# A change to a kernel

A Trainium2 kernel in raw Bass. Each change is traced through the code before it is run; then its result is given, and at the end why.

## The inputs

From the reference program:

~~~python
kernel_name = 'mk_vit_tower_postln_d1_tok_img256_r4_6442ec'
~~~

The reference program's inputs, by name, type and shape:

~~~text
x: float32 [32, 1, 224, 224]
L0_tok_W: float32 [64, 49]
L0_tok_b: float32 [64]
L0_tok_pos: float32 [1, 1024, 64]
L0_attn_Wq: float32 [64, 64]
L0_attn_bq: float32 [64]
L0_attn_Wk: float32 [64, 64]
L0_attn_bk: float32 [64]
L0_attn_Wv: float32 [64, 64]
L0_attn_bv: float32 [64]
L0_attn_Wo: float32 [64, 64]
L0_attn_bo: float32 [64]
L0_ffn_gate_w: float32 [64, 8]
L0_ffn_gate_b: float32 [8]
L0_ffn_w1: float32 [8, 64, 256]
L0_ffn_b1: float32 [8, 256]
L0_ffn_w2: float32 [8, 256, 64]
L0_ffn_b2: float32 [8, 64]
~~~

## The kernel

This version passes the check below. Parts that the changes do not touch are left out, as marked.

~~~python
from contextlib import ExitStack
import numpy as np
import concourse.bass as bass
from concourse import mybir
F32 = mybir.dt.float32
F32R = mybir.dt.float32r
BF16 = mybir.dt.bfloat16
U32 = mybir.dt.uint32
ALU = mybir.AluOpType
ACT = mybir.ActivationFunctionType
AX = mybir.AxisListType
NB = 32
S = 1024
D = 64
PATCH = 49
P = 128
NT = S // P
T = NB * S
E = 8
FF = 256
CAP = -(-5 * T // (4 * E))
EPS = 1e-5
FAR = float(1 << 20)
FMAX = 3.4028235e38
ROW = D + 2
KTOK = D + 1 + PATCH
KA = D + 1
CG = D + E
GH = CG + 2
GP = D - 1 + GH
GT = CG + 1
HALF = 512
QT = HALF // P
HB = FF // P
W1C = FF + 1
W2C = HB * D + HB
UNIT = 256
UT = UNIT // P
PAIRS = 2
CT = PAIRS * UT
REGION = T + UNIT
DUMMY = E * REGION
SLOTS = DUMMY + UNIT
BIG = float(1 << 19)
PACK = 1 << 19
NC = (NB * S // UNIT + E) // 4
HOST = [*range(6, NB + 1)]
INSIDE = len(HOST)
def image_of(c):
    if c < INSIDE:
        return (HOST[c] - 3) // 2 * 2
    for n in (NB - 4, NB - 2):
        if c < n - 1:
            return n
    return NB - 1
IMAGE = [image_of(c) for c in range(NC)]
TABLES = sorted(set(IMAGE))
TAKEN = [4 * IMAGE.count(n) for n in TABLES]
STARTS = [sum(TAKEN[:i]) for i in range(len(TABLES))]
UNITS = sum(TAKEN)
LEFT = max(TAKEN)
LAST = IMAGE.index(NB - 1)
NBUF = 5
NOUT = 4
WIDE = (P, P, 1, E, E, NT, E, E * E, LEFT, E, E + 1)
DEEP = (KTOK, D, D, D, E, 1, KA)
def build(nc, x, posT, wqk, wide, deep, w, out):
    slots = nc.dram_tensor("slots", (SLOTS, ROW), F32, kind="Internal").ap()
    with ExitStack() as ctx:
        def sb(name, shape, dt=F32):
            return ctx.enter_context(nc.sbuf_tensor(name, shape, dt))
        def ps(name, shape):
            return ctx.enter_context(nc.psum_tensor(name, shape, F32))
        def sem(name):
            return ctx.enter_context(nc.semaphore(name))
        def views(tile, widths):
            at, parts = 0, []
            for w in widths:
                parts.append(tile[:, at:at + w])
                at += w
            return parts
# ... lines 82 to 98 left out
        w_px = sb("w_px", [KTOK, GP])
        w_j = sb("w_j", [P, GT])
        free = sb("free", [P, UT, ROW])
        xt = sb("xt", [P, 3, S])
        hi = [sb(f"hi{i}", [P, S], F32R) for i in range(3)]
        lo = [sb(f"lo{i}", [P, S], F32R) for i in range(3)]
        hx = [sb(f"hx{i}", [P, S], F32R) for i in range(3)]
        lx = [sb(f"lx{i}", [P, S], F32R) for i in range(3)]
        sh = [sb(f"sh{i}", [P, HALF], F32R) for i in range(2)]
        ones_r = sb("ones_r", [P, P], F32R)
        mx = sb("mx", [P, 2, P])
        pT = [sb(f"pT{i}", [P, S]) for i in range(4)]
        vv = sb("vv", [P, 2, NT, D])
        hh = sb("hh", [P, 2, NT, GH])
        uu = sb("uu", [P, S])
        rs = sb("rs", [P, NT])
        kz = sb("kz", [P, NT])
        mk = sb("mk", [P, NT])
        rm = sb("rm", [P, NT])
        tt = sb("tt", [P, NT, CG])
        uc = sb("uc", [P, NT, CG])
        sq = sb("sq", [P, NT, D])
        vs = sb("vs", [P, NT])
        ve = sb("ve", [P, NT])
        rstd = sb("rstd", [P, NT])
        lg = sb("lg", [P, NT, E])
        lb = sb("lb", [P, NT, E])
        lm = sb("lm", [P, NT])
        ld = sb("ld", [P, NT, E])
# ... lines 128 to 159 left out
        tab = sb("tab", [P, UNITS], U32)
        b_w = sb("b_w", [P, NBUF, PAIRS, 2, W1C + W2C])
        b_in = sb("b_in", [P, NBUF, 2, CT, ROW])
        b_x = sb("b_x", [P, CT, 2 * D])
        b_xT = sb("b_xT", [P, PAIRS, UNIT])
        b_h = sb("b_h", [P, HB, 2, PAIRS, UNIT])
        b_yT = sb("b_yT", [P, PAIRS, UNIT])
        b_eps = sb("b_eps", [P, 1])
        b_p = sb("b_p", [P, NT, D])
        b_fin = sb("b_fin", [P, NT, D], mybir.dt.uint8)
        b_pos = sb("b_pos", [P, NT, D])
        b_neg = sb("b_neg", [P, NT, D])
        b_n = sb("b_n", [P, NT, D])
        b_u = sb("b_u", [P, NT, D])
        b_mu = sb("b_mu", [P, NT])
        b_mm = sb("b_mm", [P, NT])
        b_c = sb("b_c", [P, NT, D])
        b_sq = sb("b_sq", [P, NT, D])
        b_vs = sb("b_vs", [P, NT])
        b_sd = sb("b_sd", [P, NT])
        sd = sb("sd", [P, NT])
        b_rs = sb("b_rs", [P, NT])
        b_o = sb("b_o", [P, NOUT, NT, D])
        b_ix = sb("b_ix", [P, NOUT, NT], U32)
        p_misc = ps("p_misc", [P, 2, HALF])
        p_sm = ps("p_sm", [P, 2, HALF])
        p_st = ps("p_st", [P, 2, HALF])
        p_u = ps("p_u", [P, 2, HALF])
        def flat(t):
            return t[:, :, :].rearrange("p a b -> p (a b)")
        def tiles(t, w):
            return t[:, :, 0:4 * w].rearrange("p a (t c) -> p a t c", c=w)
        def four(ap):
            return ap.rearrange("p (a t) c -> p a t c", a=2)
        def per_token(ap, n):
            return ap.unsqueeze(2).broadcast_to([P, NT, n])
        def per_column_e(ap, n):
            return ap.unsqueeze(1).broadcast_to([P, n, E])
        def per_column(ap, n):
            return ap.unsqueeze(1).broadcast_to([P, NT, n])
        def unit_rows(at):
            return slots[bass.ds(at, UNIT), :].rearrange("(p j) w -> p j w", j=UT)
        out_rows = out.rearrange("b s d -> (b s) d")
        turned = tiles(p_misc, GT)
        p_pos = p_sm[:, 1, 0:NT * E].rearrange("p (j e) -> p j e", e=E)
        p_cnt = p_sm[:, 1, NT * E:NT * E + E]
        def banks(c):
            if c < INSIDE:
                return p_misc[:, 0, :], (p_misc, p_misc), p_misc[:, 0, :]
            return p_st[:, 0, :], (p_misc, p_u), p_sm[:, 0, :]
        def back_place(c):
            return p_misc[:, 1, :] if c < INSIDE and HOST[c] < NB else p_st[:, 1, :]
        def turned_back(c):
            return back_place(c).rearrange("p (j u d) -> p u j d", j=CT, d=D)
# ... lines 214 to 251 left out
        prob_ready = sem("prob_ready")
        c_loaded = [sem(f"c_loaded{i}") for i in range(NBUF)]
        b_x_ready = sem("b_x_ready")
        b_t_done = sem("b_t_done")
        b_xT_ready = sem("b_xT_ready")
        b_h_done = sem("b_h_done")
        b_relu = sem("b_relu")
        b_y_done = sem("b_y_done")
        b_yT_ready = sem("b_yT_ready")
        b_back_done = sem("b_back_done")
        b_p_ready = sem("b_p_ready")
        b_clip_ready = sem("b_clip_ready")
        b_n_ready = sem("b_n_ready")
        b_num_ready = sem("b_num_ready")
        b_u_ready = sem("b_u_ready")
        b_mu_ready = sem("b_mu_ready")
        b_mm_ready = sem("b_mm_ready")
        b_c_ready = sem("b_c_ready")
        b_sq_ready = sem("b_sq_ready")
        b_vs_ready = sem("b_vs_ready")
        b_sd_ready = sem("b_sd_ready")
        b_rs_ready = sem("b_rs_ready")
        b_o_ready = sem("b_o_ready")
        b_scattered = [sem(f"b_scattered{i}") for i in range(NOUT)]
        set_link = sem("set_link")
        pool_step = sem("pool_step")
        last_sd_ready = sem("last_sd_ready")
        last_rows_ready = sem("last_rows_ready")
        POOL_SET = 2
        GS = 13
        NW = 4
        def of_parity(n, p, per):
            return (per // 2) * n + per - (per // 2) * p
        def run_windows(step, rounds):
            for b in range(-2, NB + 2):
                step(b, b % 6, lambda k: (b + k) // 3, lambda k: 0 <= b + k < NB)
            rounds()
        def chunk_of(b):
            return HOST.index(b) if b in HOST else None
        def max_place(n, j):
            return p_st if isinstance(n, int) and n == 0 and j % 2 else p_sm
        def projected(n, r):
            return p_u if n == 0 and r == 0 else p_misc
        def after(eng, s, value):
            if not isinstance(value, int) or value > 0:
                eng.wait_ge(s, value)
        def wait_apart(eng, s, value):
            if not isinstance(value, int):
                value = eng.lower_val(value)
                eng.wait_ge(w_loaded, 16 * NW)
            if not isinstance(value, int) or value > 0:
                eng.wait_ge(s, value)
        PS = 2
        block = ctx.enter_context(nc.Block())
        @block.sync
        def _(sp):
            sp.dma_start(xt[KA:KTOK, 0, :], x[0, :, :]).then_inc(x_loaded[0], 16)
            for dst, src in ((c_deep[:, :], deep), (w_qk[:, :], wqk),
                             (xt[0:D, :, :], posT.unsqueeze(1).broadcast_to([D, 3, S])), (c_wide[:, :], wide)):
                sp.dma_start(dst, src).then_inc(w_loaded, 16)
            for n in (1, 2):
                sp.dma_start(xt[KA:KTOK, n, :], x[n, :, :]).then_inc(x_loaded[n], 16)
            def store_free_rows():
                sp.wait_ge(pool_set, POOL_SET)
                for e in range(E + 1):
                    sp.dma_start(unit_rows(e * REGION), free[:, :, :]).then_inc(free_stored, 16)
            def load_patches(n):
                sp.wait_ge(v_done, 2 * n - 4)
                sp.wait_ge(w_loaded, 16 * NW)
                sp.dma_start(xt[KA:KTOK, n % 3, :], x[n, :, :]).then_inc(x_loaded[n % 3], 16)
            def load_chunk(c):
                r = c % NBUF
                sp.wait_ge(table_ready, TABLES.index(IMAGE[c]) + 1)
                at, e = [], []
                for u in range(2 * PAIRS):
                    named = sp.value_load(tab[0:1, 2 * PAIRS * c + u:2 * PAIRS * c + u + 1], min_val=0,
                                          max_val=PACK * (E - 1) + DUMMY)
                    at.append((named & (PACK - 1)).with_bounds(min_val=0, max_val=DUMMY))
                    e.append((named >> 19).with_bounds(min_val=0, max_val=E - 1))
                if c == 0:
                    sp.wait_ge(free_stored, 16 * (E + 1))
                for p in range(2):
                    sp.wait_ge(scattered[p], 16 * NT * ((IMAGE[c] + 2 - p) // 2))
                if c >= NBUF:
                    sp.wait_ge(b_u_ready, c - NBUF + 1)
                    sp.wait_ge(b_yT_ready, c - NBUF + 1)
                for k in range(2 * PAIRS):
                    v, u = k // 2, k % 2
                    t = slice(v * UT, (v + 1) * UT)
                    sp.dma_start(b_in[:, r, u, t, :], unit_rows(at[k])).then_inc(c_loaded[r], 16)
                    sp.dma_start(b_w[:, r, v, u, :], w[bass.ds(e[k], 1), :, :].rearrange("a k f -> (a k) f"))\
                        .then_inc(c_loaded[r], 16)
            def step(b, c, third, has):
                par = c % 2
                if b == 2:
                    store_free_rows()
                if has(2):
                    n, t = b + 2, (b + 2) % 3
                    sp.wait_ge(hi_ready, n + 1)
                    if n >= 3:
                        sp.wait_ge(st_done, NT * (n - 2))
                    for dst, src in ((hx[t][0:D, :], hi[t][D:P, :]), (hx[t][D:P, :], hi[t][0:D, :])):
                        sp.dma_start(dst.bitcast(F32), src.bitcast(F32)).then_inc(spread_hi[t], 16)
                    sp.wait_ge(lo_ready, n + 1)
                    for dst, src in ((lx[t][0:D, :], lo[t][D:P, :]), (lx[t][D:P, HALF:S], lo[t][0:D, HALF:S])):
                        sp.dma_start(dst.bitcast(F32), src.bitcast(F32)).then_inc(spread_lo[t], 16)
                if chunk_of(b + 1) is not None:
                    load_chunk(chunk_of(b + 1))
                if has(3) and has(0):
                    load_patches(b + 3)
            def rounds():
                for c in range(INSIDE, NC):
                    load_chunk(c)
            run_windows(step, rounds)
            for r in range(NOUT):
                missing = 16 * UT if r == (NC - 1) % NOUT else 0
                sp.wait_ge(b_scattered[r], 16 * NT * len(range(r, NC, NOUT)) - missing)
        @block.tensor
        def _(pe):
            pe.wait_ge(w_loaded, 16 * NW)
            pe.wait_ge(setup_v, 1)
            pe.matmul(p_misc[0:D, 0, 0:D], w_v[:, :], w_oTp[:, :], start=True, stop=True)
# ... lines 374 to 428 left out
            def max_turn(n, p):
                wait_apart(pe, max_done, NT * n + NT)
                pe.transpose(p_sm[:, 0, 0:P], mx[:, p, :], c_id[:, :]).then_inc(mt_done, 1)
# ... lines 432 to 471 left out
            def rows_turn(c):
                r = c % NBUF
                pe.wait_ge(c_loaded[r], 64 * PAIRS * (c // NBUF + 1))
                pe.wait_ge(b_x_ready, c + 1)
                if c < INSIDE:
# ... lines 477 to 484 left out
            def turn_back(c):
                place = back_place(c)
                pe.wait_ge(b_yT_ready, c + 1)
                if c >= 1:
                    pe.wait_ge(b_p_ready, c)
                for j in range(CT):
                    last = pe.transpose(place[:, j * P:(j + 1) * P], b_yT[:, j // UT, j % UT * P:(j % UT + 1) * P], c_id[:, :])
                last.then_inc(b_back_done, 1)
# ... lines 493 to 528 left out
            def positions(n):
# ... lines 530 to 540 left out
                pe.matmul(p_pos, strict16[:, :], per_column(ohs[:, :], E), start=False, stop=True)\
                    .then_inc(pos_done, 1)
            def step(b, c, third, has):
                par = c % 2
                q = 1 - par
                if has(0):
                    max_turn(b, par)
                if has(-2):
                    positions(b - 2)
                if b == -1:
                    project(0, q, 0, True)
                if has(2):
                    qk_product(b + 2, par)
                m, back = chunk_of(b), chunk_of(b - 1)
                for k in range(NT):
                    if has(0):
                        scores(b, k)
                    if has(1):
                        max_scores(b + 1, k)
                    if has(-1):
                        if k == 0:
                            weighted_sum(b - 1, q, 3)
                        if k == 1:
                            turn_sums(b - 1, has(2))
                    if k == 2 and has(0):
                        weighted_sum(b, par, 0)
                    if m is not None and k == 2:
                        rows_turn(m)
                    if back is not None and b <= NB and k == 2:
                        pe.wait_ge(t_ready, min(b, NB))
                        turn_back(back)
                    if has(1) and (k == 6 or k == 3 and b >= 0):
                        project(b + 1, q, k // 6, has(2))
                    if m is not None and k in (4, 5):
                        up(m, k - 4)
                    if m is not None and k == 7:
                        down(m)
                    if has(0):
                        if k in (4, 5):
                            weighted_sum(b, par, 1, (k - 4,))
                        if k == 7:
                            weighted_sum(b, par, 2)
            def rounds():
                rows_turn(INSIDE)
                for c in range(INSIDE, NC):
                    up(c, 0)
                    if c == INSIDE:
                        pe.wait_ge(exp_done, NT * NB)
                    turn_back(c - 1)
                    up(c, 1)
                    if c + 1 < NC:
                        rows_turn(c + 1)
                    down(c)
                turn_back(NC - 1)
            run_windows(step, rounds)
        @block.scalar
        def _(act):
# ... lines 598 to 601 left out
            def qk_high(n):
                act.wait_ge(qk_done, n + 1)
                if n >= 3:
                    act.wait_ge(st_done, NT * (n - 2))
                act.activation(hi[n % 3][:, :], flat(p_misc), ACT.Copy).then_inc(hi_ready, 1)
            def v_copy(n, p, r):
                act.wait_ge(v_done, 2 * n + r + 1)
# ... lines 609 to 613 left out
                act.activation(vv[:, p, t, 0:D - 1].rearrange("p (a t) c -> p a t c", a=2),
                               pv[:, :, :, 0:D - 1], ACT.Copy)
                act.activation(hh[:, p, t, :].rearrange("p (a t) c -> p a t c", a=2),
                               pv[:, :, :, D - 1:GP], ACT.Copy).then_inc(v_ready, 1)
            def exponent(n, k):
                act.wait_ge(st_done, NT * n + k + 1)
                after(act, pv_done, 4 * n + k // 2 - 1)
                act.activation(pT[k % 4][:, :], flat(p_st), ACT.Exp).then_inc(exp_done, 1)
            def u_copy(n):
                act.wait_ge(pv_done, 4 * n + 4)
                after(act, turn_done, n)
                act.activation(uu[:, :], flat(p_u), ACT.Copy).then_inc(u_ready, 1)
            def square(n):
                act.wait_ge(uc_ready, n + 1)
                after(act, vs_ready, n)
                act.activation(sq[:, :, :], uc[:, :, 0:D], ACT.Square).then_inc(sq_ready, 1)
            def last_deviation():
                act.wait_ge(vs_ready, NB)
                act.activation(sd[:, :], vs[:, :], ACT.Sqrt, bias=b_eps[:, 0:1], scale=1.0 / D)\
                    .then_inc(last_sd_ready, 1)
            def gate_exp(n):
                act.wait_ge(gap_ready, n + 1)
                after(act, prob_ready, n)
                act.activation(ex[:, :, :], ld[:, :, :], ACT.Exp).then_inc(ex_ready, 1)
            def rows_beside(c):
                r = c % NBUF
                act.wait_ge(c_loaded[r], 64 * PAIRS * (c // NBUF + 1))
                if c >= 1:
                    act.wait_ge(b_t_done, c)
                act.activation(b_x[:, :, :].rearrange("p j (u d) -> p u j d", d=D), b_in[:, r, :, :, 0:D], ACT.Copy)\
                    .then_inc(b_x_ready, 1)
            def xT_copy(c):
                act.wait_ge(b_t_done, c + 1)
                if c >= 1:
                    act.wait_ge(b_h_done, 2 * PAIRS * HB * c)
                act.activation(b_xT[:, :, :].rearrange("p v r -> p (v r)"), banks(c)[0], ACT.Copy)\
                    .then_inc(b_xT_ready, 1)
            def rectify(c, f):
                r, place = c % NBUF, banks(c)[1][f]
                if c >= 1:
                    act.wait_ge(b_y_done, c)
# ... lines 655 to 658 left out
                                       bias=b_w[:, r, v, u, W1C + HB * D + f:W1C + HB * D + f + 1]).then_inc(b_relu, 1)
            def sums_copy(c):
                r = c % NBUF
                act.wait_ge(b_y_done, c + 1)
                if c >= 1:
                    act.wait_ge(b_back_done, c)
                for v in range(PAIRS):
                    for u in range(2):
                        h = slice(u * D, (u + 1) * D)
                        last = act.activation(b_yT[h, v, :], banks(c)[2][h, v * UNIT:(v + 1) * UNIT], ACT.Identity,
                                              bias=b_w[h, r, v, u, FF:W1C])
                last.then_inc(b_yT_ready, 1)
            def squares(c):
                act.wait_ge(b_c_ready, c + 1)
                if c >= 1:
                    act.wait_ge(b_vs_ready, c)
                act.activation(b_sq[:, :, :], b_c[:, :, :], ACT.Square).then_inc(b_sq_ready, 1)
            def deviation(c):
                act.wait_ge(b_vs_ready, c + 1)
                if c >= 1:
                    act.wait_ge(b_rs_ready, c)
                act.activation(b_sd[:, :], b_vs[:, :], ACT.Sqrt, bias=b_eps[:, 0:1], scale=1.0 / D)\
                    .then_inc(b_sd_ready, 1)
            def step(b, c, third, has):
                par = c % 2
                q = 1 - par
                m, back, done = chunk_of(b), chunk_of(b - 1), chunk_of(b - 2)
                if has(2):
                    qk_high(b + 2)
                if m is not None:
                    rows_beside(m)
                for k in range(NT):
                    if k == 1 and has(-1):
                        u_copy(b - 1)
                    if done is not None and b <= NB and k == 2:
                        deviation(done)
                    if has(0):
                        exponent(b, k)
                    if m is not None and k == 2:
                        xT_copy(m)
                    if k == 5 and b == NB:
                        last_deviation()
                    if m is not None and k in (4, 5):
                        rectify(m, k - 4)
                    if k == 3 and has(-1):
                        square(b - 1)
                    if k == 7 and has(-1):
                        gate_exp(b - 1)
                    if k in (3, 6) and has(1):
                        v_copy(b + 1, q, k // 6)
                if m is not None:
                    sums_copy(m)
                if back is not None and b <= NB:
                    squares(back)
            def rounds():
                rows_beside(INSIDE)
                xT_copy(INSIDE)
                for c in range(INSIDE, NC):
                    deviation(c - 2)
                    rectify(c, 0)
                    if c + 1 < NC:
                        rows_beside(c + 1)
                    rectify(c, 1)
                    if c + 1 < NC:
                        xT_copy(c + 1)
                    sums_copy(c)
                    squares(c - 1)
                deviation(NC - 2)
                squares(NC - 1)
                deviation(NC - 1)
            run_windows(step, rounds)
        @block.vector
        def _(dve):
            links = [1]
            def link(ins):
                links[0] += 1
                ins.then_inc(set_link, 1)
                dve.wait_ge(set_link, links[0])
# ... lines 737 to 747 left out
            dve.tensor_copy(w_all[:, GP - 1:GP], w_qk[:, D:D + 1])
            dve.tensor_copy(w_j[:, GT - 1:GT], c_sum[:, :])
            dve.tensor_copy(w_cg[:, 0:D], c_centre[:, :])
            dve.tensor_copy(w_lj[:, 0:D], c_id[0:D, 0:D])
# ... lines 752 to 760 left out
            dve.wait_ge(setup_p, 3)
            dve.tensor_scalar(w_qkx[:, 0:D], p_u[0:KTOK, 0, 0:D], D ** -0.5, None, ALU.mult)
            dve.tensor_copy(w_qkx[:, D:2 * D], p_u[0:KTOK, 0, D:2 * D])
            dve.tensor_copy(w_px[:, :], p_u[0:KTOK, 1, 0:GP]).then_inc(setup_v, 1)
            dve.tensor_copy(id16[:, :], c_id[:, :])
            dve.tensor_copy(strict16[:, :], c_strict[:, :])
            dve.scalar_tensor_tensor(out=c_neg[:, :], in0=c_id[:, 0:QT], scalar=-1.0, in1=c_id[:, D:D + QT],
                                     op0=ALU.mult, op1=ALU.subtract)
            dve.memset(mx[:, :, :], 0.0)
            dve.memset(ones_r[:, :].bitcast(F32), 1.0)
# ... lines 771 to 777 left out
            def qk_low(n):
                dve.wait_ge(hi_ready, n + 1)
                if n >= 3:
                    dve.wait_ge(st_done, NT * (n - 2))
                dve.tensor_tensor(lo[n % 3][:, :], flat(p_misc), hi[n % 3][:, :].bitcast(F32), ALU.subtract)\
                    .then_inc(lo_ready, 1)
            def row_max(n, p, j):
                dve.wait_ge(sm_done, NT * n + j + 1)
                if j == 0:
                    after(dve, mt_done, n - 1)
                at = D * (j // QT) + j % QT
                dve.tensor_reduce(mx[:, p, at:at + 1], flat(max_place(n, j)), AX.X, ALU.max).then_inc(max_done, 1)
            def shift(n, p):
                dve.wait_ge(mt_done, n + 1)
                after(dve, st_done, NT * n - NT)
                dve.tensor_tensor(
                    sh[p][:, :].rearrange("p (b c) -> p b c", c=P),
                    p_sm[:, 0, 0:P].unsqueeze(1).broadcast_to([P, QT, P]),
                    c_neg[:, :].unsqueeze(2).broadcast_to([P, QT, P]), ALU.mult).then_inc(shift_ready, 1)
            TS = 3
            def attend(n, p):
                def step(i, ins):
                    ins.then_inc(tail_v, 1)
                    dve.wait_ge(tail_v, TS * n + i)
                dve.wait_ge(turn_done, n + 1)
                dve.wait_ge(v_ready, 2 * n + 2)
                after(dve, uc_ready, n)
                dve.reciprocal(rs[:, :].rearrange("p (a t) -> p a t", a=2), turned[:, :, :, GT - 1])
                step(1, dve.tensor_scalar(kz[:, :], hh[:, p, :, GH - 1], 0.0, None, ALU.not_equal))
                step(2, dve.scalar_tensor_tensor(out=mk[:, :], in0=hh[:, p, :, GH - 2], scalar=0.0,
                                                 in1=kz[:, :], op0=ALU.not_equal, op1=ALU.mult))
                step(3, dve.tensor_tensor(rm[:, :], rs[:, :], mk[:, :], ALU.mult))
                dve.tensor_tensor(four(tt[:, :, :]), turned[:, :, :, 0:CG],
                                  four(per_token(rm[:, :], CG)), ALU.mult).then_inc(t_ready, 1)
            def last_residual():
                dve.wait_ge(t_ready, NB)
                dve.wait_ge(pool_step, PS * (NB - 1))
                dve.wait_ge(sq_ready, NB - 1)
                dve.tensor_tensor(uc[:, :, :], tt[:, :, :], hh[:, (NB - 1) % 2, :, 0:CG], ALU.add)\
                    .then_inc(uc_ready, 1)
            def last_rows():
                p = (NB - 1) % 2
                dve.wait_ge(scattered[p], of_parity(NB - 3, p, 16 * NT))
                dve.tensor_tensor(rows[:, p, :, 0:D], uc[:, :, 0:D], per_token(rstd[:, :], D), ALU.mult)
                dve.tensor_scalar(rows[:, p, :, D + 1], rows[:, p, :, D + 1], float(2 * S), None, ALU.add)\
                    .then_inc(last_rows_ready, 1)
            def sum_squares(n):
                dve.wait_ge(sq_ready, n + 1)
                after(dve, rstd_ready, n)
                dve.tensor_reduce(vs[:, :], sq[:, :, :], AX.X, ALU.add).then_inc(vs_ready, 1)
            def gate_step(n, i, ins):
                ins.then_inc(tail_g, 1)
                dve.wait_ge(tail_g, GS * n + i)
            def gate_logits(n):
                dve.wait_ge(rstd_ready, n + 1)
                gate_step(n, 1, dve.tensor_tensor(lg[:, :, :], uc[:, :, D:CG],
                                                  per_token(rstd[:, :], E), ALU.mult))
                gate_step(n, 2, dve.tensor_tensor(lb[:, :, :], lg[:, :, :],
                                                  per_column(c_gb[:, :], E), ALU.add))
                gate_step(n, 3, dve.tensor_reduce(lm[:, :], lb[:, :, :], AX.X, ALU.max))
            def gate_gaps(n):
                after(dve, ex_ready, n)
                dve.tensor_tensor(ld[:, :, :], lb[:, :, :], per_token(lm[:, :], E), ALU.subtract)\
                    .then_inc(gap_ready, 1)
                dve.wait_ge(gap_ready, n + 1)
                gate_step(n, 4, dve.scalar_tensor_tensor(
                    out=pri[:, :, :], in0=ld[:, :, :], scalar=0.0, in1=per_column(c_desc[:, :], E),
                    op0=ALU.is_equal, op1=ALU.mult))
                gate_step(n, 5, dve.tensor_reduce(pm[:, :], pri[:, :, :], AX.X, ALU.max))
            def gate_choice(n):
                gate_step(n, 6, dve.tensor_tensor(oh[:, :, :], pri[:, :, :], per_token(pm[:, :], E),
                                                  ALU.is_equal))
                with nc.allow_low_precision("counts up to 8"):
                    dve.tensor_reduce(ohs[:, :], oh[:, :, :].rearrange("p j e -> p e j"), AX.X, ALU.add)\
                        .then_inc(oh_ready, 1)
            def probability(n, p):
                dve.wait_ge(ex_ready, n + 1)
                gate_step(n, 8, dve.tensor_reduce(se[:, :], ex[:, :, :], AX.X, ALU.add))
                dve.reciprocal(pr[:, :], se[:, :])
            steps = [0]
            def table(ins):
                steps[0] += 1
                ins.then_inc(table_step, 1)
                dve.wait_ge(table_step, steps[0])
            def count_rows():
                table(dve.tensor_tensor(t_cnt[:, :], p_cnt, c_base[:, :], ALU.add))
            def full_units(n):
                last = n == TABLES[-1]
                if last:
                    table(dve.tensor_scalar(t_up[:, :], t_cnt[:, :], float(UNIT - 1), None, ALU.add))
                ends = t_up if last else t_cnt
                table(dve.tensor_scalar(t_f[:, :], ends[:, :], -UNIT, None, ALU.bitwise_and))
                table(dve.tensor_tensor(t_av[:, :], t_f[:, :], c_next[:, 0:E], ALU.subtract))
                if last:
                    table(dve.tensor_tensor(t_s[:, 0:E], t_cnt[:, :], t_av[:, :], ALU.subtract))
                table(dve.tensor_tensor(t_cum[:, :, :], per_column_e(t_av[:, :], E),
                                        c_tri[:, :].rearrange("p (a b) -> p a b", b=E), ALU.mult))
                table(dve.tensor_reduce(t_c[:, 1:E + 1], t_cum[:, :, :], AX.X, ALU.add))
            def past_experts(n):
                k = TAKEN[TABLES.index(n)]
                table(dve.tensor_tensor(t_ge[:, 0:k, :], c_unit[:, 0:k].unsqueeze(2).broadcast_to([P, k, E]),
                                        per_column_e(t_c[:, 1:E + 1], k), ALU.is_ge))
                begin, end = (t_s, t_cnt) if n == TABLES[-1] else (c_next, t_f)
                table(dve.tensor_tensor(t_da[:, :], begin[:, 1:E + 1], end[:, :], ALU.subtract))
            def name_units(n):
                i = TABLES.index(n)
                k, at = TAKEN[i], STARTS[i]
                table(dve.scalar_tensor_tensor(out=t_rd[:, 0:k, :], in0=per_column_e(t_da[:, :], k), scalar=float(PACK),
                                               in1=t_ge[:, 0:k, :], op0=ALU.add, op1=ALU.mult))
                table(dve.tensor_reduce(t_r[:, 0:k], t_rd[:, 0:k, :], AX.X, ALU.add))
                dve.scalar_tensor_tensor(out=tab[:, at:at + k], in0=t_r[:, 0:k], scalar=c_next[:, 0:1],
                                         in1=c_unit[:, 0:k], op0=ALU.add, op1=ALU.add).then_inc(table_ready, 1)
            def name_last(n):
                i = TABLES.index(n)
                k, at = TAKEN[i], STARTS[i]
                table(dve.tensor_reduce(t_e[:, 0:k], t_ge[:, 0:k, :], AX.X, ALU.add))
                table(dve.tensor_scalar(t_ex[:, 0:k], t_e[:, 0:k], float(E - 1), None, ALU.min))
                table(dve.tensor_tensor(t_rd[:, 0:k, :], t_ge[:, 0:k, :], per_column_e(t_da[:, :], k), ALU.mult))
                table(dve.tensor_reduce(t_r[:, 0:k], t_rd[:, 0:k, :], AX.X, ALU.add))
                table(dve.scalar_tensor_tensor(out=t_rb[:, 0:k], in0=t_r[:, 0:k], scalar=t_s[:, 0:1],
                                               in1=c_unit[:, 0:k], op0=ALU.add, op1=ALU.add))
                table(dve.tensor_scalar(t_rc[:, 0:k], t_rb[:, 0:k], float(DUMMY), None, ALU.min))
                dve.scalar_tensor_tensor(out=tab[:, at:at + k], in0=t_ex[:, 0:k], scalar=float(PACK),
                                         in1=t_rc[:, 0:k], op0=ALU.mult, op1=ALU.add).then_inc(table_ready, 1)
            def take_units(n):
                rows_taken = float(UNIT * TAKEN[TABLES.index(n)])
                table(dve.tensor_scalar(t_m[:, :], t_c[:, :], rows_taken, None, ALU.min))
                table(dve.tensor_tensor(t_x[:, :], t_m[:, 1:E + 1], t_m[:, 0:E], ALU.subtract))
                table(dve.tensor_tensor(c_next[:, 0:E], c_next[:, 0:E], t_x[:, :], ALU.add))
            def slot_read(n):
                dve.wait_ge(pos_done, n + 1)
                if n in TABLES:
                    count_rows()
                gate_step(n, 7, dve.scalar_tensor_tensor(out=kp[:, :, :], in0=p_pos, scalar=float(CAP),
                                                         in1=oh[:, :, :], op0=ALU.is_le, op1=ALU.mult))
                dve.tensor_tensor(pa[:, :, :], p_pos, per_column(c_slot0[:, :], E), ALU.add)\
                    .then_inc(pos_read, 1)
            def slot_index(n, p):
                dve.wait_ge(pos_read, n + 1)
                gate_step(n, 9, dve.tensor_tensor(pc[:, :, :], pa[:, :, :], oh[:, :, :], ALU.mult))
                gate_step(n, 10, dve.tensor_reduce(si[:, :], pc[:, :, :], AX.X, ALU.add))
                gate_step(n, 11, dve.tensor_reduce(kept[:, :], kp[:, :, :], AX.X, ALU.add))
                after(dve, scattered[p], of_parity(n - 2, p, 16 * NT) if n >= 2 else 0)
                dve.tensor_tensor(rows[:, p, :, D], kept[:, :], pr[:, :], ALU.mult).then_inc(prob_ready, 1)
                gate_step(n, 12, dve.tensor_copy(idx[:, p, :], si[:, :]))
                with nc.allow_low_precision("counts up to 256"):
                    gate_step(n, 13, dve.tensor_tensor(acc[:, :], acc[:, :], ohs[:, :], ALU.add))
            def weigh(c):
                r = c % NBUF
                dve.wait_ge(b_back_done, c + 1)
                if c >= 1:
                    dve.wait_ge(b_num_ready, c)
                dve.tensor_tensor(b_p[:, :, :].rearrange("p (u j) d -> p u j d", u=2), turned_back(c),
                                  b_in[:, r, :, :, D].unsqueeze(3).broadcast_to([P, 2, CT, D]), ALU.mult)\
                    .then_inc(b_p_ready, 1)
            def finite(c):
                dve.wait_ge(b_p_ready, c + 1)
                dve.tensor_scalar(b_fin[:, :, :], b_p[:, :, :], 0.0, 0.0, ALU.mult, ALU.is_equal)
                dve.tensor_scalar(b_pos[:, :, :], b_p[:, :, :], 0.0, 1e4, ALU.max, ALU.min)
            def to_numbers(c):
                if c >= 1:
                    dve.wait_ge(b_u_ready, c)
                dve.tensor_scalar(b_neg[:, :, :], b_p[:, :, :], 0.0, -1e4, ALU.min, ALU.max)\
                    .then_inc(b_clip_ready, 1)
                dve.wait_ge(b_clip_ready, c + 1)
                dve.tensor_tensor(b_n[:, :, :], b_pos[:, :, :], b_neg[:, :, :], ALU.add).then_inc(b_n_ready, 1)
                dve.wait_ge(b_n_ready, c + 1)
                dve.copy_predicated(b_n[:, :, :], b_fin[:, :, :], b_p[:, :, :]).then_inc(b_num_ready, 1)
            def residual_sum(c):
                r, o = c % NBUF, c % NOUT
                dve.wait_ge(b_num_ready, c + 1)
                if c >= NOUT:
                    dve.wait_ge(b_scattered[o], 16 * NT * (c // NOUT))
                dve.tensor_copy(b_ix[:, o, :].rearrange("p (u j) -> p u j", u=2), b_in[:, r, :, :, D + 1])
                dve.tensor_tensor(b_u[:, :, :].rearrange("p (u j) d -> p u j d", u=2),
                                  b_n[:, :, :].rearrange("p (u j) d -> p u j d", u=2), b_in[:, r, :, :, 0:D], ALU.add)\
                    .then_inc(b_u_ready, 1)
                dve.wait_ge(b_u_ready, c + 1)
                dve.tensor_reduce(b_mu[:, :], b_u[:, :, :], AX.X, ALU.add).then_inc(b_mu_ready, 1)
            def centre(c):
                dve.wait_ge(b_mu_ready, c + 1)
                dve.tensor_scalar(b_mm[:, :], b_mu[:, :], 1.0 / D, None, ALU.mult).then_inc(b_mm_ready, 1)
                dve.wait_ge(b_mm_ready, c + 1)
                if c >= 1:
                    dve.wait_ge(b_o_ready, c)
                dve.tensor_tensor(b_c[:, :, :], b_u[:, :, :], per_token(b_mm[:, :], D), ALU.subtract)\
                    .then_inc(b_c_ready, 1)
            def sum_of_squares(c):
                dve.wait_ge(b_sq_ready, c + 1)
                if c >= 1:
                    dve.wait_ge(b_sd_ready, c)
                dve.tensor_reduce(b_vs[:, :], b_sq[:, :, :], AX.X, ALU.add).then_inc(b_vs_ready, 1)
            def scaled(c):
                dve.wait_ge(b_sd_ready, c + 1)
                dve.reciprocal(b_rs[:, :], b_sd[:, :]).then_inc(b_rs_ready, 1)
                dve.wait_ge(b_rs_ready, c + 1)
                dve.tensor_tensor(b_o[:, c % NOUT, :, :], b_c[:, :, :], per_token(b_rs[:, :], D), ALU.mult)\
                    .then_inc(b_o_ready, 1)
            def step(b, c, third, has):
                par = c % 2
                q = 1 - par
                m, back, done = [chunk_of(b - i) if b <= NB else None for i in range(3)]
                if has(0):
                    shift(b, par)
                if has(-2):
                    slot_read(b - 2)
                    probability(b - 2, par)
                    slot_index(b - 2, par)
                for j in range(NT):
                    if has(1):
                        row_max(b + 1, q, j)
                    if j == 0 and has(2):
                        qk_low(b + 2)
                    if j == 1 and has(-1):
                        attend(b - 1, q)
                    if j == 1 and b == NB:
                        last_residual()
                    if back is not None and j == 2:
                        weigh(back)
                    if b - 2 in TABLES[:-1]:
                        if j == 1:
                            full_units(b - 2)
                            past_experts(b - 2)
                        if j == 2:
                            name_units(b - 2)
                        if j == 3:
                            take_units(b - 2)
                    if done is not None:
                        if j == 0:
                            sum_of_squares(done)
                        if j == 2:
                            scaled(done)
                    if has(-1):
                        if j == 3:
                            sum_squares(b - 1)
                        if j == 5 and b == NB:
                            dve.wait_ge(last_sd_ready, 1)
                            dve.reciprocal(rstd[:, :], sd[:, :]).then_inc(rstd_ready, 1)
                        if j == 5:
                            gate_logits(b - 1)
                        if j == 6:
                            gate_gaps(b - 1)
                        if j == 7:
                            gate_choice(b - 1)
                        if j == 7 and b == NB:
                            last_rows()
                    if back is not None:
                        if j == 3:
                            finite(back)
                        if j == 4:
                            to_numbers(back)
                        if j == 5:
                            residual_sum(back)
                        if j == 6:
                            centre(back)
                if b - 2 == TABLES[-1]:
                    full_units(b - 2)
                    past_experts(b - 2)
                    name_last(b - 2)
            def rounds():
                for c in range(INSIDE - 1, NC):
                    sum_of_squares(c - 1)
                    weigh(c)
                    finite(c)
                    scaled(c - 1)
                    to_numbers(c)
                    residual_sum(c)
                    centre(c)
                sum_of_squares(NC - 1)
                scaled(NC - 1)
            run_windows(step, rounds)
        @block.gpsimd
        def _(pool):
            pool.memset(free[:, :, :], 0.0).then_inc(pool_set, 1)
            pool.wait_ge(pool_set, 1)
            pool.memset(free[:, :, D + 1:ROW], FAR).then_inc(pool_set, 1)
            pool.wait_ge(w_loaded, 16 * NW)
            pool.wait_ge(const_set, 2)
            for p in range(2):
                pool.tensor_scalar(rows[:, p, :, D + 1], c_tok[:, :], float((p - 2) * S), None, ALU.add)\
                    .then_inc(pool_set, 1)
            pool.wait_ge(pool_set, 4)
            def residual(n, p):
                wait_apart(pool, t_ready, n + 1)
                wait_apart(pool, v_ready, 2 * n + 2)
                wait_apart(pool, oh_ready, n)
                wait_apart(pool, sq_ready, n)
                pool.tensor_tensor(uc[:, :, :], tt[:, :, :], hh[:, p, :, 0:CG], ALU.add)\
                    .then_inc(uc_ready, 1)
            def counted(n, i, ins):
                ins.then_inc(pool_step, 1)
                wait_apart(pool, pool_step, PS * n + i)
            def norm_root(n):
                wait_apart(pool, vs_ready, n + 1)
                counted(n, 1, pool.tensor_scalar(ve[:, :], vs[:, :], 1.0 / D, EPS, ALU.mult, ALU.add))
                pool.tensor_tensor(rstd[:, :], ve[:, :], c_half[:, :], ALU.pow).then_inc(rstd_ready, 1)
            def norm_rows(n, p):
                pool.wait_ge(rstd_ready, n + 1)
                if n >= 2:
                    pool.wait_ge(scattered[p], of_parity(n - 2, p, 16 * NT))
                pool.tensor_tensor(rows[:, p, :, 0:D], uc[:, :, 0:D], per_token(rstd[:, :], D), ALU.mult)
                counted(n, 2, pool.tensor_scalar(rows[:, p, :, D + 1], rows[:, p, :, D + 1], float(2 * S), None,
                                                 ALU.add))
            def scatter(n, p, tiles):
                if 0 in tiles:
                    wait_apart(pool, prob_ready, n + 1)
                    wait_apart(pool, tail_g, GS * n + GS)
                    if n == NB - 1:
                        pool.wait_ge(last_rows_ready, 1)
                    else:
                        wait_apart(pool, pool_step, PS * n + 2)
                for j in tiles:
                    pool.indirect_dma_start(slots, bass.IndirectOffsetOnAxis(ap=idx[:, p, j:j + 1], axis=0),
                                            rows[:, p, j, :], None, bounds_check=SLOTS - 1,
                                            oob_is_err=False).then_inc(scattered[p], 16)
            def spread_out(c, tiles=range(NT)):
                o = c % NOUT
                pool.wait_ge(b_o_ready, c + 1)
                if c == LAST and 0 in tiles:
                    for i in range(NOUT):
                        pool.wait_ge(b_scattered[i], 16 * NT * len(range(i, LAST, NOUT)))
                for j in tiles:
                    pool.indirect_dma_start(out_rows, bass.IndirectOffsetOnAxis(ap=b_ix[:, o, j:j + 1], axis=0),
                                            b_o[:, o, j, :], None, bounds_check=T - 1,
                                            oob_is_err=False).then_inc(b_scattered[o], 16)
            def step(b, c, third, has):
                par = c % 2
                full = has(0)
                done = chunk_of(b - 2) if b <= NB else None
                if done is not None:
                    if b == NB:
                        scatter(b - 2, par, range(NT))
                        spread_out(done)
                        return
                    scatter(b - 2, par, range(4))
                    residual(b - 1, 1 - par)
                    scatter(b - 2, par, range(4, NT))
                    norm_root(b - 1)
                    spread_out(done, range(5))
                    norm_rows(b - 1, 1 - par)
                    spread_out(done, range(5, NT))
                    return
                if has(-2):
                    scatter(b - 2, par, range(6 if full else 4))
                if has(-1):
                    residual(b - 1, 1 - par)
                if has(-2):
                    scatter(b - 2, par, range(6, NT) if full else range(4, 6))
                if has(-1):
                    norm_root(b - 1)
                    norm_rows(b - 1, 1 - par)
                if has(-2) and not full:
                    scatter(b - 2, par, range(6, NT))
            def rounds():
                for c in range(INSIDE - 2, NC - 1):
                    spread_out(c)
                spread_out(NC - 1, range(NT - UT))
            run_windows(step, rounds)
_INS = ["x", "posT", "wqk", "wide", "deep", "w"]
def kernel(x, L0_tok_W, L0_tok_b, L0_tok_pos, L0_attn_Wq, L0_attn_bq, L0_attn_Wk, L0_attn_bk, L0_attn_Wv,
# ... lines 1138 to 1143 left out
    def columns(a):
        return a.reshape(*a.shape[:-1], P, NT).swapaxes(-1, -2).reshape(a.shape)
# ... lines 1146 to 1150 left out
    def all_rows(a):
        a = np.asarray(a, f).reshape(-1)
        return np.broadcast_to(a, (P, a.size))
# ... lines 1154 to 1178 left out
    for name in _INS:
        a = np.ascontiguousarray(arrays[name])
        given[f"in_{name}"] = a
        args.append(nc.dram_tensor(f"in_{name}", a.shape, mybir.dt.from_np(a.dtype), kind="ExternalInput").ap())
    out = nc.dram_tensor("out_0", (NB, S, D), F32, kind="ExternalOutput").ap()
# ... lines 1184 to 1187 left out
~~~

## The check

Each version is built for the chip and then run in the instruction-level simulator with its race detector on. The run must end, and the outputs must be finite and agree with the reference within bounds. A version can fail by a data race, a semaphore race, a deadlock, NaN or inf, wrong values, a read of memory that it has not written, or a refusal by the build. The simulator fills memory that was never written with NaN and refuses most reads of bytes that still belong to an earlier tile. The race detector takes semaphore waits and drains, with what follows from them, as order. Queue order serves between TensorE's matmuls and transposes, except in the row-tile case below; on another engine it does not order a compute instruction's write after an earlier compute instruction's read, whatever the distance. It also counts as data races, when nothing orders them, two engines on one PSUM bank and 32-partition quadrant, reads included; two matmuls from different row tiles of one tiling mode into one bank and quadrant; and two Pool instructions in which different Q7 cores both read or both write the same 16 partitions, the cores being counted from each operand's start partition. A wait on an engine's compute instruction covers its earlier compute instructions. Most reads of SBUF or PSUM bytes last written under another tensor's name are refused, padding included.

## Change 1, to the kernel above

~~~diff
--- before.py
+++ after.py
@@ -112,7 +112,6 @@
         hh = sb("hh", [P, 2, NT, GH])
         uu = sb("uu", [P, S])
         rs = sb("rs", [P, NT])
-        kz = sb("kz", [P, NT])
         mk = sb("mk", [P, NT])
         rm = sb("rm", [P, NT])
         tt = sb("tt", [P, NT, CG])
@@ -172,7 +171,6 @@
         b_n = sb("b_n", [P, NT, D])
         b_u = sb("b_u", [P, NT, D])
         b_mu = sb("b_mu", [P, NT])
-        b_mm = sb("b_mm", [P, NT])
         b_c = sb("b_c", [P, NT, D])
         b_sq = sb("b_sq", [P, NT, D])
         b_vs = sb("b_vs", [P, NT])
@@ -265,7 +263,7 @@
         b_num_ready = sem("b_num_ready")
         b_u_ready = sem("b_u_ready")
         b_mu_ready = sem("b_mu_ready")
-        b_mm_ready = sem("b_mm_ready")
+        b_ix_ready = sem("b_ix_ready")
         b_c_ready = sem("b_c_ready")
         b_sq_ready = sem("b_sq_ready")
         b_vs_ready = sem("b_vs_ready")
@@ -334,6 +332,7 @@
                     sp.wait_ge(scattered[p], 16 * NT * ((IMAGE[c] + 2 - p) // 2))
                 if c >= NBUF:
                     sp.wait_ge(b_u_ready, c - NBUF + 1)
+                    sp.wait_ge(b_ix_ready, c - NBUF + 1)
                     sp.wait_ge(b_yT_ready, c - NBUF + 1)
                 for k in range(2 * PAIRS):
                     v, u = k // 2, k % 2
@@ -355,10 +354,10 @@
                     sp.wait_ge(lo_ready, n + 1)
                     for dst, src in ((lx[t][0:D, :], lo[t][D:P, :]), (lx[t][D:P, HALF:S], lo[t][0:D, HALF:S])):
                         sp.dma_start(dst.bitcast(F32), src.bitcast(F32)).then_inc(spread_lo[t], 16)
+                if has(3) and has(0):
+                    load_patches(b + 3)
                 if chunk_of(b + 1) is not None:
                     load_chunk(chunk_of(b + 1))
-                if has(3) and has(0):
-                    load_patches(b + 3)
             def rounds():
                 for c in range(INSIDE, NC):
                     load_chunk(c)
@@ -668,7 +667,14 @@
                         last = act.activation(b_yT[h, v, :], banks(c)[2][h, v * UNIT:(v + 1) * UNIT], ACT.Identity,
                                               bias=b_w[h, r, v, u, FF:W1C])
                 last.then_inc(b_yT_ready, 1)
+            def numbers(c):
+                r, o = c % NBUF, c % NOUT
+                if c >= NOUT:
+                    act.wait_ge(b_scattered[o], 16 * NT * (c // NOUT))
+                act.activation(b_ix[:, o, :].rearrange("p (u j) -> p u j", u=2), b_in[:, r, :, :, D + 1], ACT.Copy)\
+                    .then_inc(b_ix_ready, 1)
             def squares(c):
+                numbers(c)
                 act.wait_ge(b_c_ready, c + 1)
                 if c >= 1:
                     act.wait_ge(b_vs_ready, c)
@@ -802,11 +808,11 @@
                 dve.wait_ge(turn_done, n + 1)
                 dve.wait_ge(v_ready, 2 * n + 2)
                 after(dve, uc_ready, n)
-                dve.reciprocal(rs[:, :].rearrange("p (a t) -> p a t", a=2), turned[:, :, :, GT - 1])
-                step(1, dve.tensor_scalar(kz[:, :], hh[:, p, :, GH - 1], 0.0, None, ALU.not_equal))
-                step(2, dve.scalar_tensor_tensor(out=mk[:, :], in0=hh[:, p, :, GH - 2], scalar=0.0,
-                                                 in1=kz[:, :], op0=ALU.not_equal, op1=ALU.mult))
-                step(3, dve.tensor_tensor(rm[:, :], rs[:, :], mk[:, :], ALU.mult))
+                step(1, dve.reciprocal(rs[:, :].rearrange("p (a t) -> p a t", a=2), turned[:, :, :, GT - 1]))
+                step(2, dve.scalar_tensor_tensor(out=mk[:, :], in0=hh[:, p, :, GH - 1], scalar=0.0,
+                                                 in1=rs[:, :], op0=ALU.not_equal, op1=ALU.mult))
+                step(3, dve.scalar_tensor_tensor(out=rm[:, :], in0=hh[:, p, :, GH - 2], scalar=0.0,
+                                                 in1=mk[:, :], op0=ALU.not_equal, op1=ALU.mult))
                 dve.tensor_tensor(four(tt[:, :, :]), turned[:, :, :, 0:CG],
                                   four(per_token(rm[:, :], CG)), ALU.mult).then_inc(t_ready, 1)
             def last_residual():
@@ -944,11 +950,8 @@
                 dve.wait_ge(b_n_ready, c + 1)
                 dve.copy_predicated(b_n[:, :, :], b_fin[:, :, :], b_p[:, :, :]).then_inc(b_num_ready, 1)
             def residual_sum(c):
-                r, o = c % NBUF, c % NOUT
+                r = c % NBUF
                 dve.wait_ge(b_num_ready, c + 1)
-                if c >= NOUT:
-                    dve.wait_ge(b_scattered[o], 16 * NT * (c // NOUT))
-                dve.tensor_copy(b_ix[:, o, :].rearrange("p (u j) -> p u j", u=2), b_in[:, r, :, :, D + 1])
                 dve.tensor_tensor(b_u[:, :, :].rearrange("p (u j) d -> p u j d", u=2),
                                   b_n[:, :, :].rearrange("p (u j) d -> p u j d", u=2), b_in[:, r, :, :, 0:D], ALU.add)\
                     .then_inc(b_u_ready, 1)
@@ -956,12 +959,10 @@
                 dve.tensor_reduce(b_mu[:, :], b_u[:, :, :], AX.X, ALU.add).then_inc(b_mu_ready, 1)
             def centre(c):
                 dve.wait_ge(b_mu_ready, c + 1)
-                dve.tensor_scalar(b_mm[:, :], b_mu[:, :], 1.0 / D, None, ALU.mult).then_inc(b_mm_ready, 1)
-                dve.wait_ge(b_mm_ready, c + 1)
                 if c >= 1:
                     dve.wait_ge(b_o_ready, c)
-                dve.tensor_tensor(b_c[:, :, :], b_u[:, :, :], per_token(b_mm[:, :], D), ALU.subtract)\
-                    .then_inc(b_c_ready, 1)
+                dve.scalar_tensor_tensor(out=b_c[:, :, :], in0=per_token(b_mu[:, :], D), scalar=-1.0 / D,
+                                         in1=b_u[:, :, :], op0=ALU.mult, op1=ALU.add).then_inc(b_c_ready, 1)
             def sum_of_squares(c):
                 dve.wait_ge(b_sq_ready, c + 1)
                 if c >= 1:
@@ -971,6 +972,8 @@
                 dve.wait_ge(b_sd_ready, c + 1)
                 dve.reciprocal(b_rs[:, :], b_sd[:, :]).then_inc(b_rs_ready, 1)
                 dve.wait_ge(b_rs_ready, c + 1)
+                if c >= NOUT:
+                    dve.wait_ge(b_scattered[c % NOUT], 16 * NT * (c // NOUT))
                 dve.tensor_tensor(b_o[:, c % NOUT, :, :], b_c[:, :, :], per_token(b_rs[:, :], D), ALU.mult)\
                     .then_inc(b_o_ready, 1)
             def step(b, c, third, has):
@@ -992,16 +995,19 @@
                         attend(b - 1, q)
                     if j == 1 and b == NB:
                         last_residual()
+                    if b - 3 in TABLES[:-1] and j == 1 and b <= NB:
+                        take_units(b - 3)
+                    if b - 2 in TABLES[:-1]:
+                        if j == 2:
+                            full_units(b - 2)
+                            past_experts(b - 2)
                     if back is not None and j == 2:
                         weigh(back)
                     if b - 2 in TABLES[:-1]:
-                        if j == 1:
-                            full_units(b - 2)
-                            past_experts(b - 2)
-                        if j == 2:
+                        if j == 3:
                             name_units(b - 2)
-                        if j == 3:
-                            take_units(b - 2)
+                            if b == NB:
+                                take_units(b - 2)
                     if done is not None:
                         if j == 0:
                             sum_of_squares(done)
@@ -1028,7 +1034,7 @@
                             to_numbers(back)
                         if j == 5:
                             residual_sum(back)
-                        if j == 6:
+                        if j == 7:
                             centre(back)
                 if b - 2 == TABLES[-1]:
                     full_units(b - 2)
@@ -1093,6 +1099,7 @@
             def spread_out(c, tiles=range(NT)):
                 o = c % NOUT
                 pool.wait_ge(b_o_ready, c + 1)
+                pool.wait_ge(b_ix_ready, c + 1)
                 if c == LAST and 0 in tiles:
                     for i in range(NOUT):
                         pool.wait_ge(b_scattered[i], 16 * NT * len(range(i, LAST, NOUT)))
~~~

### Trace

**Step 1, the hunks in order.**
- `kz` and `b_mm` are deleted (SBUF).
- Semaphore `b_mm_ready` becomes `b_ix_ready`.
- `load_chunk` gains a wait on `b_ix_ready`.
- SP issues `load_patches(b + 3)` before `load_chunk`.
- ACT gets `numbers(c)`, called first in `squares(c)`: it writes `b_ix[:, o, :]` from column D+1 of `b_in`.
- `attend`: the reciprocal becomes step 1, and two fused mask products become steps 2 and 3.
- `residual_sum` loses the `b_ix` copy and the `b_scattered` wait.
- `centre` folds the mean into one `scalar_tensor_tensor` reading `b_mu`.
- `scaled` gains the `b_scattered` wait.
- The DVE step moves `take_units` to window n+3 j=1, `full_units`/`past_experts` to j=2, `name_units` to j=3 and `centre` to j=7.
- `spread_out` gains a wait on `b_ix_ready`.

**Step 2, constants.** NC = (128+8)/4 = 34. HOST is 6..32, so INSIDE = 27. IMAGE gives 2 for HOST 6, 4 for 7 and 8, up to 28 for 31 and 32; then c=27,28 give 30 and c=29..33 give 31. TABLES = 2,4,...,28,30,31, and LAST = 29. TAKEN = 4, thirteen times 8, 8, 20: UNITS = 136 = 4·34.

**Step 3, does every chunk get `numbers` once, in order?** ACT's step calls `squares(back)` at b = HOST+1 if `b <= NB`: chunks 0 (b=7) to 25 (b=32). Rounds call `squares(c - 1)` for c=27..33, giving 26..32, then `squares(NC - 1)`. All 34 come in order, so `b_ix_ready >= c + 1` means chunk c, and only ACT increments it.

**Step 4, is the source loaded and kept?** `rows_beside(c)` on ACT already waits `c_loaded[r], 64 * PAIRS * (c // NBUF + 1)`, 128 per visit; the loads give 4·2·16 = 128. The refill of that slot by chunk c+5 now waits `sp.wait_ge(b_ix_ready, c - NBUF + 1)`, which is the new reader's count. DVE's reads stay under `b_u_ready`. The removed DVE copy preceded that increment, so the replacement wait is the one needed, and it is there.

**Step 5, is `b_ix` overwritten while a scatter reads it?** `numbers(4)` writes slot 0 after `b_scattered[0] >= 128`, chunk 0's 8 DMAs of 16. For c=33, slot 1: 33//4 = 8 visits (1,5,...,29), 1024. Chunk c's own scatters cannot fill the count early, because `spread_out` waits `b_ix_ready, c + 1` first. The indirect DMA therefore reads a finished write.

**Step 6, is the operand legal?** Shapes are [P,2,4] on both sides. ACT reads fp32 SBUF and writes uint32 SBUF. The values are integers: token numbers below 32768, or FAR = 2^20. Conversion from fp32 keeps them whole, and FAR still exceeds T-1 and is dropped. The Trainium skill says cheap functions such as copy sit in every activation table set, so no function is missing. It does not say whether ACT may write uint32 to SBUF; a plain output conversion there has no printed prohibition and remains a small residue.

**Step 7, `b_o` after the wait moved.** `scaled(c)` writes `b_o[:, c % NOUT]` behind the same `b_scattered` count, placed directly before the write. `scaled(4)` waits 128 on slot 0; that holds. The other thing the old wait guarded, `b_ix`, is step 5.

**Step 8, can the new waits make a cycle?** In windows, Pool's `spread_out(c-4)` runs at HOST[c]-2, ACT's `numbers(c)` at HOST[c]+1 and DVE's `scaled(c)` at HOST[c]+2: all later. SP loads chunk c at HOST[c]-1, needing `numbers(c-5)` from HOST[c]-4. In rounds, `load_chunk(31)` needs `numbers(26)`, in ACT round 27, which needs only chunk 27 loaded and the scatter of 22. `numbers(29)` in round 30 needs the scatter of 25, which needs `scaled(25)` in DVE round 26, which needs `deviation(25)` in ACT round 27. `scaled(33)` needs scatter 29, and the `b_scattered` waits in `spread_out(LAST)` cover only chunks up to 28. Each dependency points backwards.

**Step 9, `load_patches` first.** For n=b+3 it waits `v_done >= 2b+2`, i.e. images up to b projected, done in PE step b-1 at k=6. That work uses chunks already loaded, not chunk b+1. At b=0 it waits for 2, from the two projections of image 0. No loop.

**Step 10, `attend`.** Each `step` waits `tail_v`, three per image, so TS = 3 still fits. Step 2 reads `rs` after step 1's wait, step 3 reads `mk` after step 2's, and the last product reads `rm` after step 3's. The value is (k≠0)·rs then (m≠0)·that, equal to rs times both flags. `hh` is under `v_ready`, waited above. Is overwriting `rs`, `mk`, `rm` for the next image ordered after reads? `rs` and `mk` reads lie behind waits in the same call; `rm`'s reader is the `t_ready` product, and the next `rm` write follows the wait on a later DVE instruction's `tail_v`, which covers it.

**Step 11, `centre`.** The formula is b_mu·(-1/64) + b_u: the old subtraction up to rounding. `b_mu` is now read for longer. Its next write, in `residual_sum(c+1)`, follows `dve.wait_ge(b_u_ready, c + 2)`, met by a DVE instruction issued after this read. `b_u`'s next write follows `b_num_ready`, likewise later than the read. `b_c` keeps `b_o_ready, c`: `scaled(c-1)` stands at j=2, before j=7, and in rounds before `centre(c)`. That also puts the ACT square of the old `b_c` behind.

**Step 12, does `centre` at j=7 stall anyone?** ACT's `squares(back)` comes after its eight-k loop, with `gate_exp` at k=7 earlier, and that needs only `gap_ready` from j=6. At b=32, `last_rows` waits for image 29's scatters, issued by Pool at b=31. Only delay results.

**Step 13, the tables.** For n=2: window 4 does count at slot_read, `full_units` j=2, `name_units` j=3; window 5 j=1 `take_units`; window 6 j=2 reads the new `c_next`. For n=28, `take_units` falls in window 31. For n=30, window 33 fails `b <= NB`, but window 32 j=3 calls `take_units(b - 2)`, before `full_units(31)` at the end of window 33. No count is lost or doubled. Does `t_c` survive to window 5? Image 3 is not in TABLES, so nothing rewrites it.

**Step 14, `c_next` write after the `name_units` read.** That read's instruction increments only `table_ready`. `take_units` starts with two `table(...)` calls, each waiting for an instruction issued later, and a wait covers earlier ones; only then is `c_next` written. SP's chunk for HOST 6 needs the table from window 4 and loads in window 5, so for that chunk moving to j=3 is early enough; the chunk for HOST 7 loads in window 6, the window of its own table, behind the `table_ready` wait.

**Step 15, leftovers.** No remaining printed line names `kz`, `b_mm` or `b_mm_ready`. The partly omitted bodies of `rectify` and `v_copy` are not guessed at. SBUF use shrinks, and the semaphore count is unchanged.

**Step 16, forecast.** No fault was met. The riskiest new access is ACT reading `b_in` late and writing `b_ix`; it is closed by `sp.wait_ge(b_ix_ready, c - NBUF + 1)`, the `b_scattered` wait in `numbers` and `pool.wait_ge(b_ix_ready, c + 1)`. The version should pass, with the uint32 output of ACT as the small residue.

Verdict before the run: it passes the check (chance of passing: 91 in 100).

### Result

The version passed the check. It also gave the right result on a Trainium2 chip.

## Why change 1 passed

A near version produced NaN or inf:

~~~text
NonfiniteError: slots has 16896 nan elements, 100%
~~~

From that version to this one:

~~~diff
--- before.py
+++ after.py
@@ -355,8 +355,8 @@
                     for dst, src in ((lx[t][0:D, :], lo[t][D:P, :]), (lx[t][D:P, HALF:S], lo[t][0:D, HALF:S])):
                         sp.dma_start(dst.bitcast(F32), src.bitcast(F32)).then_inc(spread_lo[t], 16)
+                if has(3) and has(0):
+                    load_patches(b + 3)
                 if chunk_of(b + 1) is not None:
                     load_chunk(chunk_of(b + 1))
-                if has(3) and has(0):
-                    load_patches(b + 3)
             def rounds():
                 for c in range(INSIDE, NC):
@@ -996,5 +996,5 @@
                     if j == 1 and b == NB:
                         last_residual()
-                    if b - 3 in TABLES[:-1] and j == 1:
+                    if b - 3 in TABLES[:-1] and j == 1 and b <= NB:
                         take_units(b - 3)
                     if b - 2 in TABLES[:-1]:
@@ -1005,5 +1005,5 @@
                         weigh(back)
                     if b - 2 in TABLES[:-1]:
-                        if j == 7:
+                        if j == 3:
                             name_units(b - 2)
                             if b == NB:
~~~

The easiest place to break is the moved `take_units`. It adds the rows just taken to `c_next`, so it must run once per table, the last one excepted.

The change gives it two call sites: `if b - 3 in TABLES[:-1] and j == 1 and b <= NB`, and `take_units(b - 2)` under `if b == NB`. But for that last test, image 30 would meet both, at b = 33 and at b = 32. `b <= NB` drops the first.

The near version lacks that test. At b = 33, 33 - 3 = 30 is in `TABLES[:-1]`, so `take_units(30)` runs again with the old `t_c`. `c_next` advances a second time, by up to 256·8 = 2048 rows over all experts, before `full_units(31)` at the end of that window. The last table then starts past rows no chunk has taken.

The message fits: 16896 = 256·66, one whole unit of `slots`, 100% NaN. Likely this is a `load_chunk` read of a unit holding no written row, since only scatters and `unit_rows(e * REGION)` write there. Which unit is not printed. The rule comes from the code.

The moved `b_ix` write is held by `b_scattered` in `numbers` and by both `b_ix_ready` waits.

The trace in hindsight. The forecast was right. Step 13 decided it: "window 33 fails `b <= NB`" while window 32 calls `take_units(b - 2)`, the guard the near version lacks. Step 16 named `b_ix` as riskiest instead; steps 4 and 5 close that with correct counts, 128 and 1024.

Step 8 is false in "which needs only chunk 27 loaded": in ACT round 27, `rows_beside(c + 1)` for chunk 28 and `deviation(25)` also stand before `squares(26)`. Chunk 28 is loaded before chunk 31, so no cycle follows.

Step 12 is false in "needs only `gap_ready` from j=6": `gate_exp` also waits on `prob_ready`, through `after(act, prob_ready, n)`. `slot_index` raises that count earlier in the same DVE window, so the conclusion stands.

Step 9 rests partly on `project`, whose body is left out. The simulator pass and the right result on the chip settle the doubt about the uint32 output in step 6.

To carry over. When a running-total update moves to a later loop trip with a separate call for the tail, list every trip that meets either condition, including drain trips past the last item, and check that each item is counted once before the next read of the total.
